# A change to a kernel

A Trainium2 kernel in raw Bass. Each change is traced through the code before it is run; then its result is given, and at the end why.

## The inputs

From the reference program:

~~~python
kernel_name = 'mk_decoder_preln_d1_seqx_r4_6592c0'
~~~

The reference program's inputs, by name, type and shape:

~~~text
x: float32 [32, 100, 256]
ctx_1024: float32 [32, 361, 256]
mask_Bx1x1xS2_if1: int32 [32, 1, 1, 361]
L0_attn_wq: float32 [1024, 256]
L0_attn_wk: float32 [1024, 256]
L0_attn_wv: float32 [1024, 256]
L0_attn_wo: float32 [256, 1024]
L0_xattn_Wq: float32 [256, 256]
L0_xattn_bq: float32 [256]
L0_xattn_Wk: float32 [256, 256]
L0_xattn_bk: float32 [256]
L0_xattn_Wv: float32 [256, 256]
L0_xattn_bv: float32 [256]
L0_xattn_Wo: float32 [256, 256]
L0_xattn_bo: float32 [256]
L0_ffn_centroids: float32 [8, 256]
L0_ffn_w1: float32 [8, 256, 1024]
L0_ffn_b1: float32 [8, 1024]
L0_ffn_w2: float32 [8, 1024, 256]
L0_ffn_b2: float32 [8, 256]
L0_ffn_gamma: float32 [8, 256]
L0_ffn_beta: float32 [8, 256]
~~~

## The kernel

This version passes the check below. Parts that the changes do not touch are left out, as marked.

~~~python
import math
from contextlib import ExitStack
import concourse.bass as bass
from concourse import mybir
F32 = mybir.dt.float32
F32R = mybir.dt.float32r
I32 = mybir.dt.int32
U32 = mybir.dt.uint32
ALU = mybir.AluOpType
ACT = mybir.ActivationFunctionType
AX_X = mybir.AxisListType.X
B, S, D = 32, 100, 256
KD = D // 128
EPS = 1e-5
H1, HD1 = 16, 64
O1 = H1 * HD1
QUAD = 4
QUADS = B // QUAD
QT_TOK = QUAD * S
GH = 4
GB = H1 // GH
GQ = QUAD * GB
ROWS = S * O1 // HD1
NT = O1 // 128
S2 = 361
S2E = S2 + 1
H2, HD2 = 16, 16
KT = [121, 121, 119]
KT0 = [0, 121, 242]
HG = 8
# ... lines 31 to 38 left out
HALVES = (2, 2, 2, 1) + (2, 2, 1) * 2 + (2, 1) * 5
EARLY_BATCHES = B - 6
LAST = 5
# ... lines 42 to 47 left out
def split3(pe, out, hi_l, lo_l, hi_r, lo_r, first, last):
    pe.matmul(out, hi_l, lo_r, start=first, stop=False)
    pe.matmul(out, lo_l, hi_r, start=False, stop=False)
    return pe.matmul(out, hi_l, hi_r, start=False, stop=last)
def constants(nc, c):
    with nc.semaphore("pool_step") as pool_step, nc.Block() as block:
# ... lines 54 to 83 left out
def reach(eng, semaphore, value):
    if isinstance(value, int) and value <= 0:
        return
    eng.wait_ge(semaphore, value)
def at_batch(tensor, b, cols):
    if isinstance(b, int):
        return tensor[:, b, cols]
    return tensor[:, bass.ds(b, 1), cols].rearrange("p b d -> p (b d)")
def stage_for_cross_attention(c, ctx, nc):
    at = [0]
# ... lines 94 to 98 left out
    c.wk_st, c.wv_st, c.wq_sb = weight(), weight(), weight()
    c.bq_sb, c.bk_sb, c.bv_sb = take(KD), take(KD), take(KD)
# ... lines 101 to 104 left out
    c.first_context = take(KD * S2).rearrange("p (k s) -> p k s", k=KD)
    at[0] = 2 * KD * O1 - 4 * (S // GB) * NT
    c.wo_sb = weight()
    c.bo_sb = take(D)[0:S]
    ROWS_AT = 2192
    c.rows = c.stage[:, ROWS_AT:ROWS_AT + 3 * 2 * ROWW].rearrange("p (u t d) -> p u t d", u=3, d=ROWW)
    c.rows_loaded = [ctx.enter_context(nc.semaphore(f"rows4_loaded{n}")) for n in range(3)]
# ... lines 112 to 117 stand in the diff
            return ctx.enter_context(nc.sbuf_tensor(name, shape, dt))
        def psum(name, shape, dt=F32):
            return ctx.enter_context(nc.psum_tensor(name, shape, dt))
        def sem(name):
# ... lines 122 to 129 stand in the diff
        rstd = sb("rstd", [S, QUAD])
        xn = sb("xn", [S, QUAD, D])
        x_hi = sb("x_hi", [128, KD, QT_TOK], F32R)
        x_lo = sb("x_lo", [128, KD, QT_TOK], F32R)
        q_t = sb("q_t", [128, 2, ROWS])
        k_t = sb("k_t", [128, 2, ROWS])
# ... lines 136 to 146 left out
        SQ = S // GB
        o_part = c.stage[:, 2 * KD * O1 - 4 * SQ * NT:2 * KD * O1].rearrange("p (u g c) -> p u g c", u=2, g=2)
        ps_p = [psum(f"ps_p{i}", [128, 512]) for i in range(2)]
        ps_s = [psum(f"ps_s{i}", [128, 512]) for i in range(2)]
        ps_t = [psum(f"ps_t{i}", [128, 512]) for i in range(2)]
# ... lines 152 to 155 left out
        pool_passed = c.pool_passed
# ... lines 157 to 159 left out
        PIECES = [(qk, half) for half in range(2) for qk in range(2)]
        piece_loaded = [sem(f"piece_loaded{n}") for n in range(len(PIECES))]
        w_hi_ready = sem("w_hi_ready")
        w_lo_ready = sem("w_lo_ready")
# ... lines 164 to 166 left out
        stats_ready = sem("stats_ready")
        mv_ready = sem("mv_ready")
        eps_added = sem("eps_added")
        rstd_ready = sem("rstd_ready")
        xn_ready = sem("xn_ready")
        filled = sem("filled")
# ... lines 173 to 177 left out
        q_hi_ready = sem("q_hi_ready")
# ... lines 179 to 194 left out
        FQ, FV = KD, KD + 2 * NT
        FILLS = FV + 2 * QUAD
# ... lines 197 to 199 left out
        ROUNDS_FROM = FV + 4
# ... lines 201 to 209 left out
        def bank(f):
# ... lines 211 to 213 left out
            return ps_t[n % 2] if n < ROUNDS_FROM and n % 4 >= 2 else ps_p[n % 2]
        def banks_before(f):
# ... lines 216 to 222 stand in the diff
        INPUT_AT = GB + 2
        def batch_of(g):
# ... lines 225 to 242 left out
        def columns(w, qk, half):
            return w[:, qk, :, O1 // 2 * half:O1 // 2 * (half + 1)]
        block = ctx.enter_context(nc.Block())
        @block.sync
        def _(sp):
# ... lines 248 to 305 left out
            sp.wait_ge(c.cross["bias_ready"], 1)
            sp.dma_start(cross["kb"], c.bias_b.bitcast(F32)).then_inc(c.cross["bias_stored"], 16)
# ... lines 308 to 313 stand in the diff
                act.wait_ge(piece_loaded[n], 16)
                act.copy(columns(w_hi, *PIECES[n]), columns(w_stage, *PIECES[n])).then_inc(w_hi_ready, 1)
            def leading_bits(q):
                for k in range(KD):
                    act.wait_ge(filled, q * FILLS + (k + 1))
# ... lines 319 to 322 left out
            def values_out(q, f):
# ... lines 324 to 329 left out
                act.copy(v_tok[0:64, i % 2, 512 * v:512 * (v + 1)], bank(f)[0:64, :]).then_inc(drained_act, 1)
            def round_operands(q, r):
                if r >= 2:
                    act.wait_ge(scores_ready, q * GQ + 2 * (r - 1))
# ... lines 334 to 339 stand in the diff
                        heads_out(q, f)
                    else:
                        values_out(q, f)
                act.wait_ge(drained_act, q * FILLS + ROUNDS_FROM)
                act.wait_ge(drained_dve, q * FILLS + ROUNDS_FROM)
                if isinstance(q, int) and q == 0:
                    act.wait_ge(pairs_cleared, 1)
                round_operands(q, 0)
# ... lines 348 to 353 stand in the diff
                        if not last:
                            heads_out(q + 1, f)
# ... lines 356 to 384 left out
        def _(pool):
            pool.memset(v_ext[:, :, :, HD1:HD1 + 1], 1.0).then_inc(ones_ready, 1)
            pool.memset(k_pair[:].bitcast(F32), 0.0).then_inc(pairs_cleared, 1)
            def inverse_root(q):
                pool.wait_ge(mv_ready, q * QUAD + QUAD)
                pool.sem_inc(pool_passed, 1)
                pool.tensor_scalar(var_eps[:], mv[:, :, 1], EPS, None, ALU.add).then_inc(eps_added, 1)
                pool.wait_ge(eps_added, q + 1)
                pool.tensor_tensor(rstd[:], var_eps[:], c.minus_half[0:S, 0:QUAD], ALU.pow).then_inc(rstd_ready, 1)
# ... lines 394 to 400 stand in the diff
            inverse_root(0)
# ... lines 402 to 404 left out
            pool.memset(c.mask_t, 0).then_inc(c.cross["mask_cleared"], 1)
# ... lines 406 to 416 left out
            def split_outputs(q, r):
                s0 = SQ * (r % GB)
                hi, lo = (t[:, :, :, s0:s0 + SQ] for t in (o_hi, o_lo))
                src = o_part[:, r % 2].rearrange("p g (s t) -> p g t s", t=NT)
                pool.wait_ge(ot_copied_act, q * 2 * GQ + 4 * (r + 1))
                if r % GB == 0:
                    reach(pool, y_ready, q * QUAD + 2 * (r // GB))
                pool.sem_inc(pool_passed, 1)
# ... lines 425 to 431 stand in the diff
                    for g in in_round(r):
# ... lines 433 to 435 left out
                        pool.tensor_tensor(diag[:, g % 2],
# ... lines 437 to 444 stand in the diff
            cross_masks()
# ... lines 446 to 453 stand in the diff
                for i in range(QUAD):
                    dve.bn_aggr(mv[:, i], stats[:, i]).then_inc(mv_ready, 1)
            def low_bits(n):
                dve.wait_ge(w_hi_ready, n + 1)
                hi, lo, src = (columns(t, *PIECES[n]) for t in (w_hi, w_lo, w_stage))
                dve.tensor_tensor(lo, src, hi.bitcast(F32), ALU.subtract).then_inc(w_lo_ready, 1)
            dve.wait_ge(x_first, 16)
            for i in range(QUAD):
                add_stats(0, i)
# ... lines 463 to 469 stand in the diff
            low_bits(0)
            def trailing_bits(q):
                for k in range(KD):
                    dve.wait_ge(drained_act, q * FILLS + (k + 1))
# ... lines 474 to 487 left out
            def next_input(q):
                if not isinstance(q, int):
                    dve.wait_ge(x_loaded, 16 * (QUADS - 2))
                elif q == 1:
                    dve.wait_ge(x_second, 16)
                for i in range(QUAD):
                    add_stats(q, i)
# ... lines 495 to 500 stand in the diff
                        values_out(q, f)
                        continue
                    heads_out(q, f)
                dve.wait_ge(drained_act, q * FILLS + ROUNDS_FROM)
# ... lines 505 to 508 left out
                for r in range(-1, ROUNDS + TAIL):
# ... lines 510 to 528 left out
                    if r == ROUNDS and not last:
                        trailing_bits(q + 1)
# ... lines 531 to 538 stand in the diff
                            dve.wait_ge(y_ready, q * QUAD + (i - i % 2 + 2))
                            xb = at_batch(c.x, q * QUAD + i, slice(0, D))
                            dve.tensor_tensor(xb, ps_y[i // 2][0:S, D * (i % 2):D * (i % 2 + 1)], xb,
                                              ALU.add).then_inc(x1_ready, 1)
# ... lines 543 to 554 left out
        def _(pe):
# ... lines 556 to 566 left out
            def heads_in(q, f):
# ... lines 568 to 573 left out
                if isinstance(q, int) and q == 0 and t % 4 == 0:
                    pe.wait_ge(w_lo_ready, t // 2 + qk + 1)
                for k in range(KD):
                    ins = split3(pe, bank(f)[:, 0:QT_TOK], w_hi[:, qk, k, 128 * t:128 * (t + 1)],
# ... lines 578 to 583 stand in the diff
                    pe.wait_ge(drained_act, q * FILLS + (PLACE[f] + 1 - banks_before(f)))
                    pe.wait_ge(drained_dve, q * FILLS + (PLACE[f] + 1 - banks_before(f)))
                    if f in (FV, FV + 1) and isinstance(q, int) and q == 0:
# ... lines 587 to 594 stand in the diff
                    lo, r = 64 * (i % 2), (quarter_of(g) * GH + h) * S
                    return src[lo:lo + 64, i // 2, r:r + S]
# ... lines 597 to 601 left out
                for r in range(-1, ROUNDS + TAIL):
# ... lines 603 to 623 left out
                    for g in in_round(r - 2):
# ... lines 625 to 630 left out
                        for h in range(GH):
                            ins = pe.matmul(ps_o[g % 2][0:S, (HD1 + 1) * h:(HD1 + 1) * (h + 1)],
# ... lines 633 to 650 stand in the diff
                    for h in range(GH):
                        for g in pair:
                            pe.matmul(ps_t[g % 2][0:S, S * h:S * (h + 1)], head(k_t, g, h), head(q_t, g, h),
# ... lines 654 to 669 left out
                    for g in in_round(r - 3):
                        if last_round_of_pair(r - 3):
                            i = batch_of(g)
                            pe.wait_ge(o_lo_ready, q * ROUNDS + (r - 2))
                            if i >= 2:
                                pe.wait_ge(x1_ready, q * QUAD + 2)
# ... lines 676 to 683 stand in the diff
                            ins.then_inc(y_ready, 1)
            turn_x(0)
# ... lines 686 to 693 left out
def cross_attention(nc, c, ctxT, wo, bo, kb_dram, kd, qd, ones_dram, centT, xs, moe):
    with ExitStack() as ctx:
        def sb(name, shape, dt=F32):
            return ctx.enter_context(nc.sbuf_tensor(name, shape, dt))
        def psum(name, shape, dt=F32):
            return ctx.enter_context(nc.psum_tensor(name, shape, dt))
        def sem(name):
            return ctx.enter_context(nc.semaphore(name))
# ... lines 702 to 734 stand in the diff
        r_stats = sb("r_stats", [S, 6])
# ... lines 736 to 754 left out
        ps_p = [psum(f"psb_p{i}", [128, 512]) for i in range(2)]
        ps_s = [psum(f"psb_s{i}", [128, 512]) for i in range(2)]
        ps_t = [psum(f"psb_t{i}", [128, 512]) for i in range(2)]
# ... lines 758 to 760 left out
        dve_passed = c.dve_passed
# ... lines 762 to 774 stand in the diff
        eps_added = sem("eps2_added")
# ... lines 776 to 795 stand in the diff
        max_ready = sem("max2_ready")
# ... lines 797 to 825 left out
        K0, Q0, K1, MT1, RT, V0, MT0, V1, V2, XT = range(10)
        KEYS = (K0, K1)
        FILLS = 10
# ... lines 829 to 873 left out
        def _(sp):
            def ones(n):
                return ones_dram.rearrange("r n -> (r n)")[0:n].rearrange("(o n) -> o n", o=1)
            def context(b, p):
                reach(sp, c_lo_ready, b - 1)
# ... lines 879 to 887 stand in the diff
                         ones(16 * S2E)).then_inc(ones_placed, 16)
            def store(b, p):
# ... lines 890 to 907 left out
            def pack(b, p, half):
# ... lines 909 to 916 left out
                cols = slice(2 * KD * S2E * half, 2 * KD * S2E * (half + 1))
                keys = kd[p].rearrange("t (r u) n -> (t r) (u n)", u=4)[:, cols]
                sp.wait_ge(k_stored, b * 16 + 16)
                for at, src in ((0, keys), (64, keys[0:32])):
# ... lines 921 to 927 stand in the diff
                pack(b, p, 1)
            def step(b, p):
# ... lines 930 to 938 stand in the diff
            over_batches(sp, step)
# ... lines 940 to 949 left out
            load_rows(sp, c, 1, xs)
# ... lines 951 to 958 stand in the diff
                reach(pool, k_filled, (b - 2) * 2 + 2)
                pool.sem_inc(pool_passed, 1)
                pool.tensor_copy(c_hi[:, p, :, 0:S2], c_t[p]).then_inc(c_hi_ready, 1)
                pool.wait_ge(c_hi_ready, b + 1)
                pool.tensor_tensor(c_lo[:, p, :, 0:S2], c_t[p], c_hi[:, p, :, 0:S2].bitcast(F32),
                                   ALU.subtract).then_inc(c_lo_ready, 1)
            def inverse_root(b):
                pool.wait_ge(mv_ready, b + 1)
                pool.sem_inc(pool_passed, 1)
                pool.tensor_scalar(var_eps[:], mv[:, 1:2], EPS, None, ALU.add).then_inc(eps_added, 1)
                pool.wait_ge(eps_added, b + 1)
                pool.tensor_tensor(rstd[:], var_eps[:], c.minus_half[0:S, 0:1], ALU.pow).then_inc(rstd_ready, 1)
# ... lines 971 to 1032 left out
            def routing(b, p):
                if not isinstance(b, int) or 0 <= b - 2 < B:
                    normalised_features(b - 2)
                _, found_now, placed_now = chosen(b)
                if found_now is not None:
# ... lines 1038 to 1047 stand in the diff
            add_output_bias(0)
            inverse_root(2)
# ... lines 1050 to 1085 left out
                if n < B - 1:
                    send_last_rows(n - 1)
# ... lines 1088 to 1094 stand in the diff
                reach(act, q_filled, b)
                act.copy(x_t[:], bank(pp, XT)[:, 0:KD * S]).then_inc(xt_copied, 1)
            def queries(b, pp):
                act.wait_ge(q_filled, b + 1)
                reach(act, q_stored, (b - 1) * 64)
                for g in range(KD):
                    ins = act.activation(q_st[:, pp, 0, g], bank(pp, Q0)[:, S * g:S * (g + 1)], ACT.Identity,
                                         bias=bq_sb[:, g:g + 1])
                ins.then_inc(q_hi_ready, 1)
            def keys(b, pp, g):
                act.wait_ge(k_filled, b * 2 + (g + 1))
                reach(act, k_stored, (b - 1) * 16)
                act.activation(k_st[:, pp, 0, g], bank(pp, KEYS[g])[:, 0:S2E], ACT.Identity,
                               bias=bk_sb[:, g:g + 1]).then_inc(k_hi_ready, 1)
            def values(b, pp, kt):
                f = (V0, V1, V2)[kt]
                act.wait_ge(v_filled, b * 3 + (kt + 1))
                if kt == 0:
                    reach(act, pv_ready, (b - 2) * 4 + 4)
                n = KT[kt]
                act.copy(v_ext[0:n, pp, kt, :, 0:HD2],
                         bank(1 - pp, f)[0:n, 0:D].rearrange("p (h d) -> p h d", h=H2)).then_inc(v_copied, 1)
# ... lines 1117 to 1144 left out
            def routing(b, p):
# ... lines 1146 to 1153 left out
                if isinstance(b, int) and b == B + 4:
                    act.copy(c.totals[:, 1], src[0:1, 0:E])
                if parts.start < parts.stop:
# ... lines 1157 to 1170 stand in the diff
            values(0, 0, 2)
            x_turned(2, 1)
# ... lines 1173 to 1216 left out
        def _(dve):
            def low_bits(j, hi, lo, st):
                dve.wait_ge(w_hi_ready, j + 1)
                dve.tensor_tensor(lo[:], st, hi[:].bitcast(F32), ALU.subtract).then_inc(w_lo_ready, 1)
            def norm_stats(b):
                reach(dve, xn_ready, b)
                dve.bn_stats(stats[:], at_batch(c.x, b, slice(0, D))).then_inc(stats_ready, 1)
                dve.wait_ge(stats_ready, b + 1)
                dve.sem_inc(dve_passed, 1)
                dve.bn_aggr(mv[:], stats[:]).then_inc(mv_ready, 1)
            def normalize(b):
                dve.wait_ge(rstd_ready, b + 1)
                reach(dve, xt_filled, b)
                dve.tensor_scalar(xn[:], at_batch(c.x, b, slice(0, D)), mv[:, 0:1], rstd[:], ALU.subtract,
                                  ALU.mult).then_inc(xn_ready, 1)
            def keys(b, pp, g):
                dve.wait_ge(k_hi_ready, b * 2 + (g + 1))
                dve.scalar_tensor_tensor(out=k_st[:, pp, 1, g], in0=bank(pp, KEYS[g])[:, 0:S2E],
                                         scalar=bk_sb[:, g:g + 1], in1=k_st[:, pp, 0, g].bitcast(F32),
                                         op0=ALU.add, op1=ALU.subtract).then_inc(k_lo_ready, 1)
            def queries(b, pp):
                dve.wait_ge(q_hi_ready, b + 1)
                for g in range(KD):
                    ins = dve.scalar_tensor_tensor(out=q_st[:, pp, 1, g], in0=bank(pp, Q0)[:, S * g:S * (g + 1)],
                                                   scalar=bq_sb[:, g:g + 1], in1=q_st[:, pp, 0, g].bitcast(F32),
                                                   op0=ALU.add, op1=ALU.subtract)
                ins.then_inc(q_lo_ready, 1)
# ... lines 1244 to 1297 left out
            def last_places(n):
# ... lines 1299 to 1303 left out
                                  ).then_inc(last_placing, 1)
                dve.wait_ge(last_placing, done + 2)
# ... lines 1306 to 1325 stand in the diff
            def step(b, p):
                first = isinstance(b, int) and b == 0
# ... lines 1328 to 1387 left out
            for n in range(B - 3, B):
                for part in range(5):
                    choose(n, n % 2, part)
                last_places(n - 1)
# ... lines 1392 to 1400 stand in the diff
                for k in range(KD):
                    ins = pe.transpose(bank(p, XT)[:, S * k:S * (k + 1)], xn[:, 128 * k:128 * (k + 1)],
                                       c.ident[0:S, 0:S])
                ins.then_inc(xt_filled, 1)
            def queries(b, p):
                bank_free(pe, b, Q0)
                pe.wait_ge(xt_copied, fill_of(b, Q0) + 1)
                for g in range(KD):
                    for k in range(KD):
                        ins = pe.matmul(bank(p, Q0)[:, S * g:S * (g + 1)], wq_sb[:, k, 128 * g:128 * (g + 1)],
                                        x_t[:, S * k:S * (k + 1)], start=(k == 0), stop=(k == KD - 1))
                ins.then_inc(q_filled, 1)
# ... lines 1413 to 1421 left out
            def values(b, p, kt):
                f = (V0, V1, V2)[kt]
                bank_free(pe, b, f)
                rows = slice(KT0[kt], KT0[kt] + KT[kt])
                for k in range(KD):
                    ins = split3(pe, bank(p, f)[0:KT[kt], 0:D], c_hi[:, 1 - p, k, rows], c_lo[:, 1 - p, k, rows],
                                 wv_hi[:, k], wv_lo[:, k], k == 0, k == KD - 1)
                ins.then_inc(v_filled, 1)
# ... lines 1430 to 1485 left out
            def routing(b, p):
# ... lines 1487 to 1512 left out
                if isinstance(b, int) and b == B + 4:
# ... lines 1514 to 1534 stand in the diff
                scores(0, 0, h)
# ... lines 1536 to 1643 left out
    link(dve, c, dve.tensor_tensor(c.tab["both"], c.upto[:], src.unsqueeze(1).to_broadcast([1, E, E]), ALU.mult))
    link(dve, c, dve.tensor_reduce(dst, c.tab["both"], AX_X, ALU.add))
# ... lines 1646 to 1701 left out
    def sb(name, shape):
        return ctx.enter_context(nc.sbuf_tensor(name, shape, F32))
# ... lines 1704 to 1711 left out
    c.w_loaded = [ctx.enter_context(nc.semaphore(f"w4_loaded{n}")) for n in range(3)]
# ... lines 1713 to 1718 left out
    at = place_of(j)
    return eng.value_load(c.tile_expert[0:1, at:at + 1], min_val=0, max_val=E - 1)
def load_rows(sp, c, j, xs):
    at, nh = place_of(j), HALVES[j]
    n = sp.value_load(c.tile_row[0:1, at:at + 1], min_val=0, max_val=E * MAXT * 2 // nh)
    src = xs.rearrange("(n t r) d -> n r t d", t=nh, r=UNIT)[bass.ds(n, 1)].rearrange("o r t d -> r (o t) d")
    sp.dma_start(c.rows[:, j % 3, 0:nh], src).then_inc(c.rows_loaded[j % 3], 16)
def send_rows_of(pool, c, n, xs):
    at = n - (B - LAST)
# ... lines 1728 to 1735 left out
        def sb(name, shape, dt=F32):
            return ctx.enter_context(nc.sbuf_tensor(name, shape, dt))
        def psum(name, shape, dt=F32):
            return ctx.enter_context(nc.psum_tensor(name, shape, dt))
        def sem(name):
            return ctx.enter_context(nc.semaphore(name))
        HID_ACT, HID_DVE = (0, 2, 4, 6, 7), (1, 3, 5)
        rows = c.rows
        w1_sb = [c.w1_sb[:, 0], c.w1_sb[:, 1], sb("w1_third", [128, KD, F])[:]]
        w2_sb = [c.w2_sb[:, 0], c.w2_sb[:, 1], sb("w2_third", [128, NF, D])[:]]
        stats = sb("stats4", [128, 2, 6])
        mv = sb("mv4", [128, 2, 2])
# ... lines 1748 to 1766 left out
        pool_passed = c.pool_passed
# ... lines 1768 to 1979 left out
def build(nc, ins, out):
    c = Shared()
    with ExitStack() as ctx:
        def sb(name, shape, dt=F32):
            return ctx.enter_context(nc.sbuf_tensor(name, shape, dt))
        c.x = sb("x_all", [S, B, ROWW])
        c.ident = sb("ident", [128, 128])
# ... lines 1987 to 1989 left out
        c.before = sb("before", [S, S])
# ... lines 1991 to 1993 left out
        v_dram = nc.dram_tensor("v_rows", (B, S, O1), F32, kind="Internal").ap()
# ... lines 1995 to 2003 left out
        c.pool_passed = ctx.enter_context(nc.semaphore("pool_passed"))
        constants(nc, c)
        kb_dram = nc.dram_tensor("key_bias_rows", (B, S2E), F32, kind="Internal").ap()
        kd = nc.dram_tensor("packed_keys", (2, 2, 128, KD * S2E), F32, kind="Internal").ap()
        qd = nc.dram_tensor("packed_queries", (2, 2, 128, KD, 2 * S), F32, kind="Internal").ap()
# ... lines 2009 to 2017 stand in the diff
            expert_buffers(nc, c, late)
# ... lines 2019 to 2054 left out
    arrays, ins = {}, {}
# ... lines 2056 to 2058 left out
        ins[name] = nc.dram_tensor(f"in_{name}", v.shape, _mybir.dt.from_np(v.dtype), kind="ExternalInput").ap()
# ... lines 2060 to 2063 left out
~~~

## The check

Each version is built for the chip and then run in the instruction-level simulator with its race detector on. The run must end, and the outputs must be finite and agree with the reference within bounds. A version can fail by a data race, a semaphore race, a deadlock, NaN or inf, wrong values, a read of memory that it has not written, or a refusal by the build. The simulator fills memory that was never written with NaN and refuses most reads of bytes that still belong to an earlier tile.

## Change 1, to the kernel above

~~~diff
--- before.py
+++ after.py
@@ -112,6 +112,24 @@
     for name in ("w2_loaded", "mask_cleared", "mask_t_loaded", "mask_b_loaded", "key_mask_ready", "bias_ready",
                  "bias_stored", "ctx_loaded", "q_cleared", "ones_stored"):
         c.cross[name] = ctx.enter_context(nc.semaphore(name + "_x"))
+FIRST = 2
+def room_for_first_batches(c, ctx, nc):
+    hi, lo = (t[:].rearrange("p i k n -> p (i k n)") for t in (c.qk_hi, c.qk_lo))
+    keys, queries, context = 4 * KD * S2E, 4 * KD * S, 2 * KD * S2E
+    c.k_st = hi[:, 0:keys].rearrange("p (u t g n) -> p u t g n", u=2, t=2, g=KD)
+    c.q_st = hi[:, keys:keys + queries].rearrange("p (u t g s) -> p u t g s", u=2, t=2, g=KD)
+    at = keys + queries
+    c.neg_max = hi[0:HG, at:at + 2 * S].rearrange("p (u s) -> p u s", u=2)
+    c.before_r = hi[0:S, at + 2 * S:at + 3 * S]
+    c.c_hi, c.c_lo = (lo[:, context * n:context * (n + 1)].rearrange("p (u k s) -> p u k s", u=2, k=KD)
+                      for n in range(2))
+    at = 2 * context
+    c.wk_hi, c.wk_lo = (lo[:, at + KD * D * n:at + KD * D * (n + 1)].rearrange("p (k n) -> p k n", k=KD)
+                        for n in range(2))
+    for name in ("w_hi_ready", "w_lo_ready", "pad_ready", "ctx1_loaded", "c_hi_ready", "c_lo_ready", "xt_filled",
+                 "q_filled", "k_filled", "xt_copied", "q_hi_ready", "q_lo_ready", "k_hi_ready", "k_lo_ready",
+                 "k_stored", "q_stored"):
+        c.cross[name] = ctx.enter_context(nc.semaphore(name + "_x"))
 def self_attention(nc, c, x, wqkT, wvT, woT, v_dram, xs, cross):
     with ExitStack() as ctx:
         def sb(name, shape, dt=F32):
@@ -122,8 +140,9 @@
             return ctx.enter_context(nc.semaphore(name))
         PAD = 256 - 2 * S
         w_stage = c.stage[:].rearrange("p (i k n) -> p i k n", i=2, k=KD)
-        w_hi = sb("w_hi", [128, 4, KD, O1], F32R)
-        w_lo = sb("w_lo", [128, 4, KD, O1], F32R)
+        w_hi, w_lo = c.qk_hi, c.qk_lo
+        vo_hi = sb("vo_hi", [128, 2, KD, O1], F32R)
+        vo_lo = sb("vo_lo", [128, 2, KD, O1], F32R)
         stats = sb("stats", [S, QUAD, 6])
         mv = sb("mv", [S, QUAD, 2])
         var_eps = sb("var_eps", [S, QUAD])
@@ -216,7 +235,14 @@
             return 4 if PLACE[f] < ROUNDS_FROM else 2
         def values_in(r):
             return {-1: (FV + 4, FV + 5), 0: (FV + 6,), 1: (FV + 7,)}.get(r, ())
+        K00, Q0, K01, K10, Q1, K11 = range(6)
+        first_x = k_t[:, 0, 0:FIRST * KD * S].rearrange("p (b n) -> p b n", b=FIRST)
+        second_context = q_t[:, 0, 0:KD * S2].rearrange("p (k s) -> p k s", k=KD)
+        FIRST_FILLS = {K00: ps_t[0], Q0: ps_t[1], K01: ps_p[0], K10: ps_p[1], Q1: ps_s[1], K11: ps_s[0]}
+        FIRST_KEYS = {K00: (0, 0), K01: (0, 1), K10: (1, 0), K11: (1, 1)}
+        FIRST_QUERIES = {Q0: 0, Q1: 1}
         ROUNDS = GQ // 2
+        FIRST_AHEAD = {ROUNDS + 1: (K00, Q0), ROUNDS + 2: (K01, K10, Q1, K11)}
         NEXT = 5
         AHEAD = {ROUNDS + 1: (FQ,), ROUNDS + 2: tuple(range(FQ + 1, FQ + NEXT))}
         TAIL = 3
@@ -308,6 +334,17 @@
             sp.wait_ge(c.cross["bias_stored"], 16)
             sp.wait_ge(c.cross["ones_stored"], 16)
             sp.wait_ge(c.cross["q_cleared"], 16)
+            for b in range(FIRST):
+                sp.wait_ge(c.cross["q_lo_ready"], b + 1)
+                for t in range(2):
+                    for a in range(2):
+                        rows = slice(64 * a, 64 * a + 64)
+                        sp.dma_start(cross["qd"][b, t, rows, :, S * a:S * (a + 1)],
+                                     c.q_st[rows, b, t].bitcast(F32)).then_inc(c.cross["q_stored"], 16)
+                sp.wait_ge(c.cross["k_lo_ready"], b * 2 + 2)
+                sp.dma_start(cross["kd"][b].rearrange("t r n -> r t n"),
+                             c.k_st[:, b].rearrange("r t g n -> r t (g n)").bitcast(F32)
+                             ).then_inc(c.cross["k_stored"], 16)
         @block.scalar
         def _(act):
             def high_bits(n):
@@ -334,6 +371,20 @@
                 pair_keys(act.copy, r, 0).then_inc(k_pair_act, 1)
                 act.copy(q_hi[:, r % 2], q_t[:, r // GB, GH * S * (r % GB):GH * S * (r % GB + 1)]
                          ).then_inc(q_hi_ready, 1)
+            def first_fill_out(f):
+                src = FIRST_FILLS[f]
+                if f in FIRST_QUERIES:
+                    b = FIRST_QUERIES[f]
+                    act.wait_ge(c.cross["q_filled"], b + 1)
+                    for g in range(KD):
+                        ins = act.activation(c.q_st[:, b, 0, g], src[:, S * g:S * (g + 1)], ACT.Identity,
+                                             bias=c.bq_sb[:, g:g + 1])
+                    ins.then_inc(c.cross["q_hi_ready"], 1)
+                else:
+                    b, g = FIRST_KEYS[f]
+                    act.wait_ge(c.cross["k_filled"], b * 2 + (g + 1))
+                    act.activation(c.k_st[:, b, 0, g], src[:, 0:S2E], ACT.Identity,
+                                   bias=c.bk_sb[:, g:g + 1]).then_inc(c.cross["k_hi_ready"], 1)
             def quad(q, last):
                 for f in body_fills():
                     if f < FV:
@@ -348,6 +399,19 @@
                 for r in range(-1, ROUNDS + TAIL):
                     for f in values_in(r):
                         values_out(q, f)
+                    if r == INPUT_AT and last:
+                        act.dma_start(second_context, cross["ctxT"][1].rearrange("(k p) s -> p k s", p=128)
+                                      ).then_inc(c.cross["ctx1_loaded"], 16)
+                        act.wait_ge(c.cross["w2_loaded"], 16 * 6)
+                        act.copy(c.wk_hi, c.wk_st).then_inc(c.cross["w_hi_ready"], 1)
+                    if r == ROUNDS and last:
+                        for b in range(FIRST):
+                            act.wait_ge(c.cross["xt_filled"], b + 1)
+                            act.copy(first_x[:, b], ps_s[0][:, KD * S * b:KD * S * (b + 1)]
+                                     ).then_inc(c.cross["xt_copied"], 1)
+                    if r == ROUNDS + 2 and last:
+                        for f in FIRST_FILLS:
+                            first_fill_out(f)
                     if r == ROUNDS and not last:
                         leading_bits(q + 1)
                     for f in AHEAD.get(r, ()):
@@ -394,7 +458,7 @@
             def split_weights(n):
                 pool.wait_ge(piece_loaded[n], 32)
                 for half in range(2):
-                    hi, lo, src = columns(w_hi, n + 2, half), columns(w_lo, n + 2, half), columns(w_stage, n, half)
+                    hi, lo, src = columns(vo_hi, n, half), columns(vo_lo, n, half), columns(w_stage, n, half)
                     pool.tensor_copy(hi, src).then_inc(vo_hi_ready, 1)
                     pool.wait_ge(vo_hi_ready, 2 * n + half + 1)
                     pool.tensor_tensor(lo, src, hi.bitcast(F32), ALU.subtract).then_inc(vo_lo_ready, 1)
@@ -425,7 +489,23 @@
                 pool.tensor_copy(hi, src).then_inc(o_hi_ready, 1)
                 pool.wait_ge(o_hi_ready, q * ROUNDS + (r + 1))
                 pool.tensor_tensor(lo, src, hi.bitcast(F32), ALU.subtract).then_inc(o_lo_ready, 1)
+            def first_contexts(b, part):
+                hi, lo = (t[:, b, :, 0:S2] for t in (c.c_hi, c.c_lo))
+                src = (c.first_context, second_context)[b]
+                if part == 0:
+                    pool.wait_ge(c.cross[("ctx_loaded", "ctx1_loaded")[b]], 16)
+                    pool.sem_inc(pool_passed, 1)
+                    pool.tensor_copy(hi, src).then_inc(c.cross["c_hi_ready"], 1)
+                else:
+                    pool.wait_ge(c.cross["c_hi_ready"], b + 1)
+                    pool.tensor_tensor(lo, src, hi.bitcast(F32), ALU.subtract).then_inc(c.cross["c_lo_ready"], 1)
             def quad(q, last):
+                if last:
+                    pool.wait_ge(filled, q * FILLS + ROUNDS_FROM)
+                    pool.sem_inc(pool_passed, 1)
+                    for t in (c.c_hi, c.c_lo):
+                        pool.memset(t[:, :, :, S2:S2E].bitcast(F32), 0.0).then_inc(c.cross["pad_ready"], 1)
+                    first_contexts(0, 0)
                 for r in range(ROUNDS + TAIL):
                     if r >= 3:
                         split_outputs(q, r - 3)
@@ -437,8 +517,13 @@
                                            c.neg_ident[0:S, 0:S].unsqueeze(1).to_broadcast([S, GH, S]),
                                            row_max[:, g // 2 % 2, g % 2].unsqueeze(2).to_broadcast([S, GH, S]),
                                            ALU.mult).then_inc(diag_ready, 1)
-                    if r == INPUT_AT and not last:
+                    if r == 0 and last:
+                        first_contexts(0, 1)
+                    if r == INPUT_AT:
                         inverse_root(q + 1)
+                    if r == INPUT_AT and last:
+                        first_contexts(1, 0)
+                        first_contexts(1, 1)
             quad(0, False)
             with pool.Fori(1, QUADS - 1) as q:
                 quad(q, False)
@@ -446,8 +531,10 @@
             quad(QUADS - 1, True)
         @block.vector
         def _(dve):
+            def batch(q, i):
+                return i if isinstance(q, int) and q == QUADS else q * QUAD + i
             def add_stats(q, i):
-                dve.bn_stats(stats[:, i], at_batch(c.x, q * QUAD + i, slice(0, D))).then_inc(stats_ready, 1)
+                dve.bn_stats(stats[:, i], at_batch(c.x, batch(q, i), slice(0, D))).then_inc(stats_ready, 1)
             def moments(q):
                 dve.wait_ge(stats_ready, q * QUAD + QUAD)
                 dve.sem_inc(dve_passed, 1)
@@ -463,7 +550,7 @@
             moments(0)
             def normalize(q, i):
                 dve.wait_ge(rstd_ready, q + 1)
-                dve.tensor_scalar(xn[:, i], at_batch(c.x, q * QUAD + i, slice(0, D)), mv[:, i, 0:1],
+                dve.tensor_scalar(xn[:, i], at_batch(c.x, batch(q, i), slice(0, D)), mv[:, i, 0:1],
                                   rstd[:, i:i + 1], ALU.subtract, ALU.mult).then_inc(xn_ready, 1)
             for i in range(QUAD):
                 normalize(0, i)
@@ -495,6 +582,22 @@
                 moments(q)
                 for i in range(QUAD):
                     normalize(q, i)
+            def first_fill_out(f):
+                src = FIRST_FILLS[f]
+                if f in FIRST_QUERIES:
+                    b = FIRST_QUERIES[f]
+                    dve.wait_ge(c.cross["q_hi_ready"], b + 1)
+                    for g in range(KD):
+                        ins = dve.scalar_tensor_tensor(out=c.q_st[:, b, 1, g], in0=src[:, S * g:S * (g + 1)],
+                                                       scalar=c.bq_sb[:, g:g + 1], in1=c.q_st[:, b, 0, g].bitcast(F32),
+                                                       op0=ALU.add, op1=ALU.subtract)
+                    ins.then_inc(c.cross["q_lo_ready"], 1)
+                else:
+                    b, g = FIRST_KEYS[f]
+                    dve.wait_ge(c.cross["k_hi_ready"], b * 2 + (g + 1))
+                    dve.scalar_tensor_tensor(out=c.k_st[:, b, 1, g], in0=src[:, 0:S2E], scalar=c.bk_sb[:, g:g + 1],
+                                             in1=c.k_st[:, b, 0, g].bitcast(F32), op0=ALU.add, op1=ALU.subtract
+                                             ).then_inc(c.cross["k_lo_ready"], 1)
             def quad(q, last):
                 for f in body_fills():
                     if f >= FV:
@@ -531,8 +634,15 @@
                     for f in AHEAD.get(r, ()):
                         if not last:
                             heads_out(q + 1, f)
-                    if r == INPUT_AT and not last:
+                    if r == INPUT_AT:
                         next_input(q + 1)
+                    if r == INPUT_AT and last:
+                        dve.wait_ge(c.cross["w_hi_ready"], 1)
+                        dve.tensor_tensor(c.wk_lo, c.wk_st, c.wk_hi.bitcast(F32), ALU.subtract
+                                          ).then_inc(c.cross["w_lo_ready"], 1)
+                    if r == ROUNDS + 2 and last:
+                        for f in FIRST_FILLS:
+                            first_fill_out(f)
                     for g in in_round(r - 3):
                         if last_round_of_pair(r - 3):
                             i = batch_of(g)
@@ -578,6 +688,35 @@
                                  w_lo[:, qk, k, 128 * t:128 * (t + 1)], x_hi[:, k], x_lo[:, k],
                                  k == 0, k == KD - 1)
                 ins.then_inc(filled, 1)
+            def first_turns(q):
+                pe.wait_ge(xn_ready, (q + 1) * QUAD + FIRST)
+                for b in range(FIRST):
+                    for k in range(KD):
+                        ins = pe.transpose(ps_s[0][:, S * (KD * b + k):S * (KD * b + k + 1)],
+                                           xn[:, b, 128 * k:128 * (k + 1)], c.ident[0:S, 0:S])
+                    ins.then_inc(c.cross["xt_filled"], 1)
+            def first_fill(f):
+                out = FIRST_FILLS[f]
+                if f in FIRST_QUERIES:
+                    b = FIRST_QUERIES[f]
+                    pe.wait_ge(c.cross["w2_loaded"], 16 * 6)
+                    pe.wait_ge(c.cross["xt_copied"], b + 1)
+                    for g in range(KD):
+                        for k in range(KD):
+                            ins = pe.matmul(out[:, S * g:S * (g + 1)], c.wq_sb[:, k, 128 * g:128 * (g + 1)],
+                                            first_x[:, b, S * k:S * (k + 1)], start=(k == 0), stop=(k == KD - 1))
+                    ins.then_inc(c.cross["q_filled"], 1)
+                else:
+                    b, g = FIRST_KEYS[f]
+                    pe.wait_ge(c.cross["w_lo_ready"], 1)
+                    pe.wait_ge(c.cross["pad_ready"], 2)
+                    pe.wait_ge(c.cross["c_lo_ready"], b + 1)
+                    pe.wait_ge(c.cross["xt_copied"], FIRST)
+                    cols = slice(128 * g, 128 * (g + 1))
+                    for k in range(KD):
+                        ins = split3(pe, out[:, 0:S2E], c.wk_hi[:, k, cols], c.wk_lo[:, k, cols],
+                                     c.c_hi[:, b, k], c.c_lo[:, b, k], k == 0, k == KD - 1)
+                    ins.then_inc(c.cross["k_filled"], 1)
             def quad(q, last):
                 def values(f):
                     i, v = value_slot(f)
@@ -587,8 +726,8 @@
                         pe.wait_ge(vo_lo_ready, f - FV + 1)
                     for k in range(KD):
                         ins = split3(pe, bank(f)[0:S, :], x_hi[:, k, S * i:S * (i + 1)],
-                                     x_lo[:, k, S * i:S * (i + 1)], w_hi[:, 2, k, 512 * v:512 * (v + 1)],
-                                     w_lo[:, 2, k, 512 * v:512 * (v + 1)], k == 0, k == KD - 1)
+                                     x_lo[:, k, S * i:S * (i + 1)], vo_hi[:, 0, k, 512 * v:512 * (v + 1)],
+                                     vo_lo[:, 0, k, 512 * v:512 * (v + 1)], k == 0, k == KD - 1)
                     ins.then_inc(filled, 1)
                 def head(src, g, h):
                     i = batch_of(g)
@@ -633,18 +772,23 @@
                                             probs[:, g % 2, S * h:S * (h + 1)],
                                             v_ext[:, i, quarter_of(g) * GH + h, :], start=True, stop=True)
                         ins.then_inc(pv_ready, 1)
-                    if r == ROUNDS and not last:
+                    if r == ROUNDS:
                         pe.wait_ge(max_ready, q * GQ + GQ)
-                        turn_x(q + 1)
-                    if r == ROUNDS + 1 and not last:
+                        if last:
+                            first_turns(q)
+                        else:
+                            turn_x(q + 1)
+                    if r == ROUNDS + 1:
                         pe.wait_ge(probs_ready, q * GQ + GQ)
-                        for f in AHEAD[r]:
-                            heads_in(q + 1, f)
-                    if r == ROUNDS + 2 and not last:
+                    if r == ROUNDS + 2:
                         pe.wait_ge(x1_ready, q * QUAD + 2)
                         pe.wait_ge(o_ready, q * GQ + GQ)
-                        for f in AHEAD[r]:
+                    for f in AHEAD.get(r, ()):
+                        if not last:
                             heads_in(q + 1, f)
+                    for f in FIRST_AHEAD.get(r, ()):
+                        if last:
+                            first_fill(f)
                     pair = in_round(r - 1)
                     if pair and r >= 2:
                         pe.wait_ge(probs_ready, q * GQ + 2 * (r - 1))
@@ -676,8 +820,8 @@
                             if isinstance(q, int) and q == 0:
                                 pe.wait_ge(vo_lo_ready, 4)
                             hi, lo = (t[:, i % 2] for t in (o_hi, o_lo))
-                            wo_hi, wo_lo = (w[:, 3].rearrange("p k n -> p (k n)").rearrange(
-                                "p (t n) -> p t n", n=D) for w in (w_hi, w_lo))
+                            wo_hi, wo_lo = (w[:, 1].rearrange("p k n -> p (k n)").rearrange(
+                                "p (t n) -> p t n", n=D) for w in (vo_hi, vo_lo))
                             for t in range(NT):
                                 ins = split3(pe, ps_y[i // 2][0:S, D * (i % 2):D * (i % 2 + 1)], hi[:, t, :],
                                              lo[:, t, :], wo_hi[:, t, :], wo_lo[:, t, :], t == 0, t == NT - 1)
@@ -702,33 +846,27 @@
         KP = KT[0]
         wq_sb, wk_st, wv_st, wo_sb = c.wq_sb, c.wk_st, c.wv_st, c.wo_sb
         bq_sb, bk_sb, bv_sb, bo_sb, key_live = c.bq_sb, c.bk_sb, c.bv_sb, c.bo_sb, c.key_live
-        wk_hi = sb("wk_hi", [128, KD, D], F32R)
-        wk_lo = sb("wk_lo", [128, KD, D], F32R)
         wv_hi = sb("wv_hi", [128, KD, D], F32R)
         wv_lo = sb("wv_lo", [128, KD, D], F32R)
         c_t = [c.first_context, sb("c_t", [128, KD, S2])[:]]
-        c_hi = sb("c_hi", [128, 2, KD, S2E], F32R)
-        c_lo = sb("c_lo", [128, 2, KD, S2E], F32R)
+        wk_hi, wk_lo, c_hi, c_lo, q_st, k_st = c.wk_hi, c.wk_lo, c.c_hi, c.c_lo, c.q_st, c.k_st
         stats = sb("stats2", [S, 6])
         mv = sb("mv2", [S, 2])
         var_eps = sb("var_eps2", [S, 1])
         rstd = sb("rstd2", [S, 1])
         xn = sb("xn2", [S, D])
         x_t = sb("x_t2", [128, KD * S])
-        q_st = sb("q_st", [128, 2, 2, KD, S], F32R)
-        k_st = sb("k_st", [128, 2, 2, KD, S2E], F32R)
         q2 = sb("q2", [98, 2, 4, 2, 2 * S], F32R)
         k2 = sb("k2", [98, 2, 4, 2, S2E], F32R)
         v_ext = sb("v_ext2", [KP, 2, 3, H2, 32])
         row_max = sb("row_max2", [S, 2, H2])
-        neg_max = sb("neg_max", [HG, 2, S], F32R)
         probs = sb("probs2", [KP, 2, 3, 4 * S])
         recip = sb("recip2", [S, H2])
         o_raw = sb("o_raw", [128, 4 * S])
         o_norm = sb("o_norm2", [S, D])
         o_t = sb("o_t2", [128, KD * S])
         cent = sb("cent", [128, KD, E])
-        before_r = sb("before_r", [S, S], F32R)
+        neg_max, before_r = c.neg_max, c.before_r
         first_w = sb("first_w", [S, E])
         nan_w = sb("nan_w", [S, E])
         region = sb("region", [S, E])
@@ -762,13 +900,13 @@
         pool_passed = c.pool_passed
         w_loaded = c.cross["w2_loaded"]
         wo_loaded = sem("wo_loaded")
-        w_hi_ready = sem("w2_hi_ready")
-        w_lo_ready = sem("w2_lo_ready")
+        w_hi_ready = c.cross["w_hi_ready"]
+        w_lo_ready = c.cross["w_lo_ready"]
         ones_placed = sem("ones_placed")
-        pad_ready = sem("pad_ready")
-        ctx_loaded = [c.cross["ctx_loaded"], sem("ctx_loaded1")]
-        c_hi_ready = sem("c_hi_ready")
-        c_lo_ready = sem("c_lo_ready")
+        pad_ready = c.cross["pad_ready"]
+        ctx_loaded = [c.cross["ctx_loaded"], c.cross["ctx1_loaded"]]
+        c_hi_ready = c.cross["c_hi_ready"]
+        c_lo_ready = c.cross["c_lo_ready"]
         live_ready = sem("live_ready")
         stats_ready = sem("stats2_ready")
         mv_ready = sem("mv2_ready")
@@ -776,20 +914,20 @@
         rstd_ready = sem("rstd2_ready")
         xn_ready = sem("xn2_ready")
         bo_added = sem("bo_added")
-        xt_filled = sem("xt_filled")
-        q_filled = sem("q_filled")
-        k_filled = sem("k_filled")
+        xt_filled = c.cross["xt_filled"]
+        q_filled = c.cross["q_filled"]
+        k_filled = c.cross["k_filled"]
         v_filled = sem("v_filled")
         mt_filled = sem("mt_filled")
-        xt_copied = sem("xt_copied")
-        q_hi_ready = sem("q2_hi_ready")
-        q_lo_ready = sem("q2_lo_ready")
-        k_hi_ready = sem("k2_hi_ready")
-        k_lo_ready = sem("k2_lo_ready")
+        xt_copied = c.cross["xt_copied"]
+        q_hi_ready = c.cross["q_hi_ready"]
+        q_lo_ready = c.cross["q_lo_ready"]
+        k_hi_ready = c.cross["k_hi_ready"]
+        k_lo_ready = c.cross["k_lo_ready"]
         v_copied = sem("v2_copied")
         mt_copied = sem("mt_copied")
-        k_stored = sem("k_stored")
-        q_stored = sem("q_stored")
+        k_stored = c.cross["k_stored"]
+        q_stored = c.cross["q_stored"]
         packed = [[sem(f"packed{p}{half}") for half in range(2)] for p in range(2)]
         max_placed = [sem(f"max_placed{half}") for half in range(2)]
         scores_ready = sem("scores2_ready")
@@ -879,9 +1017,6 @@
                 src = ctxT[row(b)].rearrange("o (k p) s -> p (o k) s", p=128) if not isinstance(b, int) else (
                     ctxT[b].rearrange("(k p) s -> p k s", p=128))
                 sp.dma_start(c_t[p], src).then_inc(ctx_loaded[p], 16)
-            context(1, 1)
-            sp.dma_start(wo_sb, wo.rearrange("(k p) n -> p k n", p=128)).then_inc(wo_loaded, 16)
-            sp.dma_start(bo_sb, bo.rearrange("(o n) -> o n", o=1).to_broadcast([S, D])).then_inc(wo_loaded, 16)
             sp.dma_start(q2[96:97].rearrange("p b u g s -> p (b u g s)").bitcast(F32),
                          ones(16 * 2 * S)).then_inc(ones_placed, 16)
             sp.dma_start(k2[97:98].rearrange("p b u g n -> p (b u g n)").bitcast(F32),
@@ -921,7 +1056,6 @@
                     sp.dma_start(k2[at:at + src.shape[0], p, us].rearrange("p u g n -> p (u g n)").bitcast(F32),
                                  src).then_inc(ready, 16)
             def pack_in(b, p):
-                store(b, p)
                 bias_of(b, p, 0)
                 pack(b, p, 0)
                 bias_of(b, p, 1)
@@ -930,9 +1064,12 @@
                 if more(b, 4):
                     context(b + 4, p)
                 if more(b, 2):
+                    store(b + 2, p)
                     pack_in(b + 2, p)
+            pack_in(0, 0)
+            sp.dma_start(wo_sb, wo.rearrange("(k p) n -> p k n", p=128)).then_inc(wo_loaded, 16)
+            sp.dma_start(bo_sb, bo.rearrange("(o n) -> o n", o=1).to_broadcast([S, D])).then_inc(wo_loaded, 16)
             sp.dma_start(cent[:], centT.rearrange("(k p) e -> p k e", p=128)).then_inc(cent_loaded, 16)
-            pack_in(0, 0)
             context(2, 0)
             pack_in(1, 1)
             context(3, 1)
@@ -951,8 +1088,8 @@
             load_weights(sp, c, 1, c.w1_sb[:, 1], c.w2_sb[:, 1], moe["w1"], moe["w2"])
         @block.gpsimd
         def _(pool):
-            pool.memset(c_hi[:, :, :, S2:S2E].bitcast(F32), 0.0).then_inc(pad_ready, 1)
-            pool.memset(c_lo[:, :, :, S2:S2E].bitcast(F32), 0.0).then_inc(pad_ready, 1)
+            pool.sem_inc(eps_added, FIRST)
+            pool.sem_inc(rstd_ready, FIRST)
             def split_context(b, p):
                 pool.wait_ge(ctx_loaded[p], (b - p) * 8 + 16)
                 reach(pool, v_filled, (b - 2) * 3 + 3)
@@ -1038,10 +1175,6 @@
                     add_counts(found_now, p)
                 if placed_now is not None:
                     send_rows(placed_now, 1 - p)
-            split_context(0, 0)
-            inverse_root(0)
-            split_context(1, 1)
-            inverse_root(1)
             pool.memset(v_ext[:, :, :, :, HD2:32], 0.0).then_inc(pad_ready, 1)
             pool.wait_ge(pad_ready, 3)
             live(0, 0)
@@ -1088,7 +1221,6 @@
         @block.scalar
         def _(act):
             act.wait_ge(w_loaded, 16 * 6)
-            act.copy(wk_hi[:], wk_st).then_inc(w_hi_ready, 1)
             act.copy(wv_hi[:], wv_st).then_inc(w_hi_ready, 1)
             def x_turned(b, pp):
                 act.wait_ge(xt_filled, b + 1)
@@ -1157,14 +1289,6 @@
                     ins = act.copy(found[:, p, parts], src[0:S, E * parts.start:E * parts.stop].rearrange(
                         "p (n e) -> p n e", e=E))
                 ins.then_inc(r_copied, 1)
-            keys(0, 0, 0)
-            x_turned(0, 1)
-            queries(0, 0)
-            keys(0, 0, 1)
-            x_turned(1, 0)
-            keys(1, 1, 0)
-            queries(1, 1)
-            keys(1, 1, 1)
             values(0, 0, 0)
             maxima(0, 0, 0)
             values(0, 0, 1)
@@ -1306,20 +1430,11 @@
                 dve.tensor_reduce(last_f[:], place[:, 1], AX_X, ALU.add).then_inc(last_placing, 1)
                 dve.wait_ge(last_placing, done + 3)
                 dve.tensor_copy(last_slots[:, k:k + 1], last_f[:]).then_inc(slot_ready, 1)
-            norm_stats(0)
-            low_bits(0, wk_hi, wk_lo, wk_st)
+            for ready in (stats_ready, mv_ready, xn_ready):
+                dve.sem_inc(ready, FIRST)
+            norm_stats(2)
             low_bits(1, wv_hi, wv_lo, wv_st)
-            keys(0, 0, 0)
-            normalize(0)
-            norm_stats(1)
-            normalize(1)
-            norm_stats(2)
-            queries(0, 0)
-            keys(0, 0, 1)
             normalize(2)
-            keys(1, 1, 0)
-            queries(1, 1)
-            keys(1, 1, 1)
             dve.tensor_copy(before_r[:], c.before[:])
             maxima(0, 0, 0, 16)
             dve.wait_ge(tables_ready, 8)
@@ -1392,9 +1507,6 @@
             last_places(B - 1)
         @block.tensor
         def _(pe):
-            pe.wait_ge(w_loaded, 16 * 6)
-            pe.wait_ge(w_lo_ready, 1)
-            pe.wait_ge(pad_ready, 2)
             def turn_x(b, p):
                 bank_free(pe, b, XT)
                 pe.wait_ge(xn_ready, fill_of(b, XT) + 1)
@@ -1514,21 +1626,13 @@
                     pe.wait_ge(counts_ready, B)
                     ins = pe.matmul(out[0:S, 0:E], c.ones_r[0:S, 0:S], counts[:, B % 2], start=True, stop=True)
                 ins.then_inc(r_filled, 1)
-            keys(-2, 0, 0)
-            turn_x(-3, 1)
-            queries(-2, 0)
-            keys(-2, 0, 1)
-            turn_x(-2, 0)
-            keys(-1, 1, 0)
-            queries(-1, 1)
-            keys(-1, 1, 1)
             pe.wait_ge(w_lo_ready, 2)
             values(-1, 1, 0)
+            values(-1, 1, 1)
             pe.wait_ge(ones_placed, 32)
             for h in range(9):
                 scores(0, 0, h)
             turn_maxima(-1, 1, 0)
-            values(-1, 1, 1)
             values(-1, 1, 2)
             turn_x(-1, 1)
             for h in range(9, 16):
@@ -2009,9 +2113,12 @@
         ones_dram = nc.dram_tensor("ones_rows", (128, 128), F32, kind="Internal").ap()
         c.stage = sb("stage", [128, 2 * KD * O1])
         c.cross = {}
+        c.qk_hi = sb("qk_hi", [128, 2, KD, O1], F32R)
+        c.qk_lo = sb("qk_lo", [128, 2, KD, O1], F32R)
         stage_for_cross_attention(c, ctx, nc)
+        room_for_first_batches(c, ctx, nc)
         cross = {"ctxT": ins["contextT"], "mask": ins["mask"], "maskT": ins["maskT"], "wq": ins["wq2T"],
-                 "wk": ins["wk2T"], "wv": ins["wv2T"], "bq": ins["bq"], "bk": ins["bk"], "bv": ins["bv"], "qd": qd, "kb": kb_dram, "ones": ones_dram}
+                 "wk": ins["wk2T"], "wv": ins["wv2T"], "bq": ins["bq"], "bk": ins["bk"], "bv": ins["bv"], "qd": qd, "kd": kd, "kb": kb_dram, "ones": ones_dram}
         self_attention(nc, c, ins["x"], ins["wqkT"], ins["wvT"], ins["woT"], v_dram, xs, cross)
         moe = {name: ins[name] for name in ("w1", "w2", "gamma", "beta", "b1", "b2", "centroids")}
         with ExitStack() as late:
~~~

### Trace

1. Hunks in order.
- `room_for_first_batches`: carves `k_st`, `q_st`, `neg_max`, `before_r` from `qk_hi` and `c_hi`, `c_lo`, `wk_hi`, `wk_lo` from `qk_lo`; sixteen semaphores move to `c.cross`.
- Weights: `w_hi`/`w_lo` become the outer `qk_hi`/`qk_lo`; V and O weights go to `vo_hi`/`vo_lo`.
- Names: `first_x` in `k_t`, `second_context` in `q_t`, `FIRST_FILLS` over `ps_t`, `ps_p`, `ps_s`.
- Sync: stores of queries and keys for batches 0 and 1 at the end of self attention.
- ACT: context DMA, `wk_hi` copy, `first_x` copies, high halves.
- Pool: `vo` split, pad memsets, `first_contexts`, `inverse_root(8)`.
- DVE: `batch(q, i)`, `next_input(8)`, `wk_lo`, low halves.
- PE: `first_turns`, `first_fill`, `vo` operands.
- Cross attention: the start-up of batches 0 and 1 is removed, counters are topped up, `store` moves out of `pack_in`, `wo` loads move.
- `build`: allocates `qk_hi`/`qk_lo`, passes `kd`.

2. Do the carvings fit? Each tensor has 2*2*1024 = 4096 words. In hi: keys 4*2*362 = 2896, queries 800, `neg_max` 200, `before_r` 100, ending at 3996. In lo: two contexts of 1448 make 2896, two weights of 512 bring 3920. Both fit without overlap. The outer pair is 32 KiB and the removed cross tensors sum to about 31.6 KiB, so growth there is small. The later expert phase now also carries the pair; its total cannot be formed from the printed lines.

3. Are Q/K weights dead when overwritten? Pool does `pool.wait_ge(filled, q * FILLS + ROUNDS_FROM)` with `ROUNDS_FROM = FV + 4`, so all 2*NT head fills are complete before the memsets. ACT passes `drained_act` and `drained_dve` at the same count before its loop, and writes `wk_hi` only at r = 6. The DVE write of `wk_lo` follows `w_hi_ready`. Those waits close it.

4. `second_context` lies in `q_t[:, 0]`, columns 0 to 721. GB = 4, so rounds 0 to 3 use `q_t[:, 0]`. PE takes pair r-1 in iteration r, so its last such read is at r = 4. The ACT DMA is at r = 6. `round_operands` waits `scores_ready` at 2*(r-1), so rounds 0 to 3 have been scored by then, and their operand copies ended before that. The exps that prove the transposed scores complete are in lines left out; old and new order on ACT put them at an earlier iteration. `first_x` in `k_t[:, 0]` is written at r = 8, later still. Nothing printed contradicts either reuse.

5. Normalising batches 0 to 3 as "quad 8": `batch` returns i, moments waits `stats_ready` 36, Pool waits `mv_ready` 36, `eps_added` 9, DVE waits `rstd_ready` 9, PE waits `xn_ready` 34. Each producer runs at its own r = 6 in the slot where other quads do the same work. The old residual writes to `c.x` are ordered through `x1_ready`, which PE waits on. The counts agree.

6. PSUM for the first fills. `first_turns` writes 400 columns of `ps_s[0]` after `max_ready` reaches GQ, so the scores there are consumed. K11 reuses `ps_s[0]` after `xt_copied` is 2. `ps_t` is reused after `probs_ready` is GQ. `ps_p` waits for `x1_ready` and `o_ready`. Q0 is 200 columns and a key fill 362, both inside a bank. Which tensors `ps_y` and `ps_o` alias is in omitted lines, so that is left open. DVE reads each bank after ACT's `q_hi_ready` or `k_hi_ready` for it, which keeps the two engines apart there.

7. Deadlock at r = 8 to 10? ACT waits `xt_filled`, PE supplies it at r = 8 after `xn_ready`. K00 needs `w_lo_ready` 1 (DVE, r = 6), `pad_ready` 2, `c_lo_ready` 1 and `xt_copied` 2 (ACT, r = 8). K10 needs `c_lo_ready` 2, from Pool at r = 6. No cycle appears. `w2_loaded` 96 is issued by sync in omitted lines.

8. Cross counters. Pool adds 2 to `eps_added` and `rstd_ready`; DVE adds 2 to `stats_ready`, `mv_ready`, `xn_ready`. `norm_stats(2)` then waits 3, `inverse_root(2)` waits `mv_ready` 3, `normalize(2)` waits `rstd_ready` 3. `w_hi_ready` gets its second increment from the `wv_hi` copy. `ctx1_loaded` is 16 from ACT, and `context(3, 1)` follows `c_lo_ready` 2, so 32 is unambiguous.

9. Now `k_stored`. The added loop runs b = 0 then 1. At b = 0 sync issues four query DMAs (+16 each) and one key DMA, `.then_inc(c.cross["k_stored"], 16)`. At b = 1 it waits `q_lo_ready` 2 and issues four more query DMAs, then waits `k_lo_ready` 4 (both DVE counts) and issues a second key DMA on the same `k_stored`. Does anything wait for the first key store in between? No printed line waits `k_stored` or `q_stored` in self attention.

10. The first consumer is `pack(0, 0)` in cross attention: `sp.wait_ge(k_stored, b * 16 + 16)`, that is 16, then reads `kd[0]`. With both stores in flight the final count is 32. The Trainium skill's DMA page says up to 16 engines post their increments independently and that completion is not FIFO per issuing engine. It warns in so many words that with two DMAs in flight on one semaphore the lower wait can pass on the later one's early completions. So 16 can be met by a mixture, with `kd[0]` not wholly landed.

11. Did the removed code order this? Before, `pack_in` ran `store(b, p)` and then `pack` with its wait, so store 1 was issued only after the wait for store 0 on the same sequencer. The steady loop still has `store(b + 2, p)` followed by `pack_in(b + 2, p)`. Only the first two batches lose that wait. `q_stored` has the same form: 128 in flight, while ACT's `reach(act, q_stored, (b - 1) * 64)` at b = 2 asks for 64.

12. Could the block boundary drain it? The end of the sync program explicitly waits `bias_stored`, `ones_stored` and `q_cleared` before the stores, and nothing after them. No printed line shows the block end waiting for DMA completion. Elsewhere some semaphores are kept one per slot (`packed`, `rows_loaded`).

13. Remaining places. The store shapes agree: [64, KD, S] into `qd`, and r, t, 724 into `kd`. `values(-1, 1, 1)` moves ahead of `scores` on PE and reads `c_hi[:, 0]`, ready since self attention. `wo_sb` loads in the cross block, after `o_part` is dead.

14. Weighing: arithmetic, carving and progress hold on the printed lines. The two overlapping stores on `k_stored` (and `q_stored`) with a wait for only the first are the clear fault, met at `pack(0, 0)`. The forecast is a semaphore race; the doubt is whether the block end drains the DMAs and the unseen bank aliases.

Verdict before the run: it fails with a semaphore race (chance of passing: 38 in 100).

### Result

The version failed with a data race.

~~~text
PsumBankConflict: PSUM bank conflict (core 0): Activation READ(ps_s0) and the earlier PE WRITE(ps_s0) both use PSUM bank 2, partitions 0-31, and nothing orders them: the earlier instruction is PE instruction #3578 and engine Activation is only synchronized with PE instructions through #3576.
Prior Instruction I-4254 :  PE Matmult out=[dt.float32@ps_s0_set+300:[[512, 128], [1, 100]]] in=[dt.float32@ident_set:[[128, 100], [1, 100]], dt.float32@xn_set+384:[[1024, 100], [1, 128]]] start_tensor_calc=True stop_tensor_calc=True is_transpose=True tile_size=(128, 128) tile_position=(0, 0)  update:S[xt_filled_x]++1
Current Instruction I-925 : ACT TensorCopy wait:S[xt_filled_x]>=1 out=[dt.float32@k_t_set:[[3200, 128], [1, 200]]] in=[dt.float32@ps_s0_set:[[512, 128], [1, 200]]]  update:S[xt_copied_x]++1
~~~

## Trying a fix

The PE write in the message is I-4254, #3578: a transpose of `xn` into `ps_s0` columns 300 to 399, so b = 1, k = 1. The reader is ACT's copy of columns 0 to 199, b = 0. `first_turns` increments `xt_filled` after each batch, and the added `act.wait_ge(c.cross["xt_filled"], b + 1)` passes at 1, ordering ACT only through #3576. Both batch 1 transposes may still run; disjoint columns of one bank collide. ACT must wait for all FIRST batches, which needs no other bank. A separate slip is mended too: as steps 9 to 11 found, the two batches of stores share `k_stored` and `q_stored`, while later waits count only the first. Before its second set, sync must wait for 64 on `q_stored` and 16 on `k_stored`.

~~~diff
--- before.py
+++ after.py
@@ -336,4 +336,6 @@
             sp.wait_ge(c.cross["q_cleared"], 16)
             for b in range(FIRST):
+                reach(sp, c.cross["q_stored"], b * 64)
+                reach(sp, c.cross["k_stored"], b * 16)
                 sp.wait_ge(c.cross["q_lo_ready"], b + 1)
                 for t in range(2):
@@ -407,5 +409,5 @@
                     if r == ROUNDS and last:
                         for b in range(FIRST):
-                            act.wait_ge(c.cross["xt_filled"], b + 1)
+                            act.wait_ge(c.cross["xt_filled"], FIRST)
                             act.copy(first_x[:, b], ps_s[0][:, KD * S * b:KD * S * (b + 1)]
                                      ).then_inc(c.cross["xt_copied"], 1)
~~~

PE gives both `xt_filled` increments without needing a copy from ACT, so waiting for 2 cannot deadlock, and K11 still waits for both copies. Sync waits only on stores it has already issued, four of 16 and one of 16, so the second set comes after every counted increment. No space or total count changes. The remaining doubt is a hidden conflict: the aliases of `ps_y` and `ps_o` are not printed, and many buffers were moved. Chance of passing: 72 in 100.

The patched version passed the check.

The pass confirms that waiting for both batches removes the bank conflict; the patched version was not run on a chip. This cures the fault but gives up the overlap of batch 0's copy with batch 1's transposes. The store waits were not tested alone, so that hunk is not proven. Standing before the query stores, the `k_stored` wait also holds those back, more order than they need; it could stand just before the key store.

## Why change 1 failed

The rule comes from the Trainium skill's page on PSUM: a TensorE write and a ScalarE read in one bank and quadrant at once raise `PSUM_COLLISION` and can return wrong data, disjoint columns included. Before the change, `queries(-2, 0)` stood between `turn_x(-3, 1)` and `turn_x(-2, 0)` on PE and waited for `xt_copied`, so batch 0's copy most likely ended before batch 1's transposes began; `fill_of` and `bank` are defined in lines left out. The new `first_turns` has no such wait between its batches. A run of the failing version on a chip is open to that error and to wrong data if the two overlap in time.

The trace in hindsight. Step 6 went wrong. It tested `first_turns` against the earlier scores ("after `max_ready` reaches GQ") and against K11, but never against its own reader. Step 7 used `xt_filled` and `xt_copied` only for progress. Three printed pieces settle it: the index `S * (KD * b + k)` keeps both batches in `ps_s[0]`, `ins.then_inc(c.cross["xt_filled"], 1)` stands inside the batch loop, and ACT waits `b + 1`.

Step 2's removed tensors sum to 7916 words, 31664 bytes, about 30.9 KiB rather than 31.6.

The fault argued in steps 9 to 11 was not reported in any run, so step 14's forecast of a semaphore race missed the failure that was met. An increment that a `wait_ge` does not count is safe if it is ordered after the wait or after the counted increments. Without the added waits, batch 1's store increments have neither order on the printed lines, unless the block's end drains the DMAs, which no printed line settles. In the patched version they come after batch 0's.

To carry over. When two batches are packed into one PSUM bank with an increment after each, check whether the reader released by the first increment shares that bank and quadrant with the writer's next batch, and whether anything orders the two; disjoint columns do not separate them.
